# A change to a kernel

A Trainium2 kernel in raw Bass. Each change is traced through the code before it is run; then its result is given, and at the end why.

## The inputs

From the reference program:

~~~python
kernel_name = 'mk_dlrm_tower_d1_rec_r8_26dd7d'
~~~

The reference program's inputs, by name, type and shape:

~~~text
r_dense_features: float32 [512, 128]
ids: int32 [512, 26]
tbl_0: float32 [1250, 128]
tbl_1: float32 [1250, 128]
tbl_2: float32 [12500, 128]
tbl_3: float32 [1000, 128]
tbl_4: float32 [1000, 128]
tbl_5: float32 [1250, 128]
tbl_6: float32 [125000, 128]
tbl_7: float32 [1250, 128]
tbl_8: float32 [1000, 128]
tbl_9: float32 [1250, 128]
tbl_10: float32 [1000, 128]
tbl_11: float32 [1000, 128]
tbl_12: float32 [1250, 128]
tbl_13: float32 [12500, 128]
tbl_14: float32 [1000, 128]
tbl_15: float32 [1250, 128]
tbl_16: float32 [12500, 128]
tbl_17: float32 [1000, 128]
tbl_18: float32 [12500, 128]
tbl_19: float32 [1000, 128]
tbl_20: float32 [1000, 128]
tbl_21: float32 [12500, 128]
tbl_22: float32 [12500, 128]
tbl_23: float32 [12500, 128]
tbl_24: float32 [1000, 128]
tbl_25: float32 [1000, 128]
W_top1: float32 [607, 512]
b_top1: float32 [512]
W_top2: float32 [512, 256]
b_top2: float32 [256]
W_top3: float32 [256, 1]
~~~

## The kernel

This version passes the check below.

~~~python
from contextlib import ExitStack
import numpy as np
import concourse.bass as bass
from concourse import mybir
ALU = mybir.AluOpType
ACT = mybir.ActivationFunctionType
F32 = mybir.dt.float32
F32R = mybir.dt.float32r
BF16 = mybir.dt.bfloat16
I32 = mybir.dt.int32
I16 = mybir.dt.int16
P = 128
B = 512
D = 128
F = 26
N = F + 1
NPAD = 32
RUN = 4
TILES = B // P
BANK = 512
H1, H2 = 512, 256
M1, M2 = H1 // P, H2 // P
ONEHOT_TABLES = [4, 10, 11, 19, 20, 24, 25, 3, 8, 14, 0]
VP = 125
CHUNKS = [8] * 10 + [10]
CH = max(CHUNKS)
SIZES = sorted(set(CHUNKS))
FIRST_COLUMN = {c: sum(x + 1 for x in SIZES if x < c) for c in SIZES}
ROW_COLUMNS = sum(c + 1 for c in SIZES)
BEFORE_TABLE = [sum(c - 1 for c in CHUNKS[:h]) for h in range(len(CHUNKS))]
VP_A = VP // 16 * 16
NOH = len(ONEHOT_TABLES)
TABLE_RING = 4
WORK_RING = 2
ROWS_RING = 3
GATHERED = [f for f in range(F) if f not in ONEHOT_TABLES]
SOURCES = [f + 1 for f in GATHERED]
GROUPS = [(t, SOURCES[i:i + 4]) for t in range(TILES) for i in range(0, len(SOURCES), 4)]
GROUPS[-1:] = [(TILES - 1, GROUPS[-1][1][:-1]), (TILES - 1, GROUPS[-1][1][-1:])]
AFTER_LOOKUP = [[], [], [0], [], [1], [2], [], [3], [4], [], [5]]
IN_GRAM = [6, 7]
BEFORE_GRAM = [[], [10, 11]]
AT_END = [[8, 9], [12]]
LAST = [13, 14, 15, 16]
ORDER = sum(AFTER_LOOKUP, []) + IN_GRAM
for _t in range(TILES - 2):
    ORDER += BEFORE_GRAM[_t] + AT_END[_t]
ORDER += LAST
assert ORDER == list(range(len(GROUPS)))
GROUPS_UP_TO = [sum(t <= tile for t, _ in GROUPS) for tile in range(TILES)]
WARM_UP = 14
HIGH, LOW = PARTS = range(2)
TRI = 3
TRIANGLE = []
_at = 0
for _i in range(0, N, TRI):
    TRIANGLE.append((_i, N - 1 - _i, _at))
    _at += TRI * (N - 1 - _i)
ZC = -(-_at // P)
ZUSED = _at
FIRST_COPIES = sum(at < P for _, _, at in TRIANGLE)
FIRST_ROWS = FIRST_COPIES * TRI
BY_VECTOR = len(TRIANGLE) - 2
def runs(features):
    out = []
    for slot, n in enumerate(features):
        if out and out[-1][1] + out[-1][2] == n:
            out[-1][2] += 1
        else:
            out.append([slot, n, 1])
    return out
def packed_w1(w1):
    first_row = [D + sum(N - 1 - a for a in range(i)) for i in range(N)]
    packed = np.zeros((ZC * P, H1), w1.dtype)
    for i, length, at in TRIANGLE:
        for u in range(TRI):
            left = N - 1 - (i + u)
            packed[at + u * length:at + u * length + left] = w1[first_row[i + u]:first_row[i + u] + left]
    chunks = list(packed.reshape(ZC, P, H1)) + [w1[0:D], w1[w1.shape[0] - D:]]
    return np.ascontiguousarray(np.stack(chunks, axis=1))
def build(nc, dense_by_column, ids, ids_by_table, tables, w1, w2, columns, identity, table_rows, out):
    with ExitStack() as ctx:
        def sb(name, shape, dt):
            return ctx.enter_context(nc.sbuf_tensor(name, shape, dt))
        def sem(name):
            return ctx.enter_context(nc.semaphore(name))
        ident_sb = sb("ident_sb", [P, P], F32)
        row_id = sb("row_id", [P, ROW_COLUMNS], F32)
        distance = sb("distance", [VP, B], F32)
        ident = ident_sb[:, :]
        zeros = sb("zeros", [P, BANK], BF16)
        ids_sb = sb("ids_sb", [P, TILES, F], I32)
        dense_sb = sb("dense_sb", [D, B], F32)
        rows_sb = sb("rows_sb", [P, ROWS_RING, len(GATHERED), D], F32)
        xt = sb("xt", [P, B // RUN, N, RUN], F32)
        table_sb = sb("table_sb", [VP, TABLE_RING, CH * D], F32)
        parts_sb = [sb(f"part{i}_sb", [VP, WORK_RING, CH * D], F32R) for i in PARTS]
        idrow = sb("idrow", [P, TABLE_RING, B], I16)
        onehot = sb("onehot", [VP, WORK_RING, CH, B], F32R)
        zz = sb("zz", [P, N + 1, NPAD], F32)
        z = sb("z", [P, ZC * P], F32)
        zt = sb("zt", [P, 2, ZC, P], F32)
        h1 = sb("h1", [P, 2, M1, P], F32)
        h2 = sb("h2", [P, TILES, M2, P], F32)
        w1_sb = sb("w1_sb", [P, ZC + 2, H1], F32)
        w1d = sb("w1d", [P, H1], F32)
        w2_sb = sb("w2_sb", [P, M1, H2], F32)
        columns_sb = sb("columns_sb", [P, M1 + 2 * M2], F32)
        b1_sb = columns_sb[:, 0:M1]
        b2_sb = columns_sb[:, M1:M1 + M2]
        w3_sb = columns_sb[:, M1 + M2:M1 + 2 * M2]
        y_sb = sb("y_sb", [P, P], F32)
        def bank(name, banks=1):
            return ctx.enter_context(nc.psum_tensor(name, [P, banks, BANK], F32))
        ps_a = bank("ps_a", 2)
        ps_rows = bank("ps_rows", 2)
        ps_gram = bank("ps_gram", 2)
        ps_z = bank("ps_z")
        ps_h2 = bank("ps_h2")
        SPB = NPAD // 2
        ids_landed = sem("ids_landed")
        ident_landed = sem("ident_landed")
        row_id_landed = sem("row_id_landed")
        dense_landed = sem("dense_landed")
        w1_landed = sem("w1_landed")
        layers_landed = sem("layers_landed")
        idrow_landed = [sem(f"idrow_landed{i}") for i in range(TABLE_RING)]
        table_landed = [sem(f"table_landed{i}") for i in range(TABLE_RING)]
        group_landed = [sem(f"group_landed{g}") for g in range(len(GROUPS))]
        zeros_ready = sem("zeros_ready")
        gram_zeroed = sem("gram_zeroed")
        w1d_summed = sem("w1d_summed")
        onehot_ready = sem("onehot_ready")
        last_onehot_ready = sem("last_onehot_ready")
        dense_copied = sem("dense_copied")
        distance_ready = sem("distance_ready")
        part_ready = [sem(f"part{i}_ready") for i in PARTS]
        lookup_done = sem("lookup_done")
        lookup_copied = sem("lookup_copied")
        group_turned = sem("group_turned")
        group_copied = sem("group_copied")
        gram_done = sem("gram_done")
        blocks_turned = sem("blocks_turned")
        first_chunk_packed = sem("first_chunk_packed")
        triangle_packed = sem("triangle_packed")
        z_turned = sem("z_turned")
        z_copied = sem("z_copied")
        h1_done = sem("h1_done")
        h1_low_ready = sem("h1_low_ready")
        h1_high_ready = sem("h1_high_ready")
        h2_done = sem("h2_done")
        h2_ready = sem("h2_ready")
        y_done = sem("y_done")
        y_copied = sem("y_copied")
        stored = sem("stored")
        def diagonal(i, length):
            flat, step = zz[:, :, :].rearrange("p m n -> p (m n)"), NPAD + 1
            first = i * step + 1
            return flat[:, first:first + TRI * step].rearrange("p (r l) -> p r l", r=TRI)[:, :, 0:length]
        def z_bank(t, c):
            return ps_rows[:, 0, :] if t == TILES - 1 and c == 0 else ps_z[:, 0, :]
        def h2_block(t, m):
            return ps_rows[:, 1, 0:P] if t == TILES - 1 and m == M2 - 1 else ps_h2[:, 0, m * P:(m + 1) * P]
        def y_row(t):
            return ps_h2[NPAD * t:NPAD * t + 1, 0, H2:H2 + P]
        block = ctx.enter_context(nc.Block())
        @block.sync
        def _(sp):
            def load_table(h):
                s, f = h % TABLE_RING, ONEHOT_TABLES[h]
                if h >= TABLE_RING:
                    sp.wait_ge(lookup_done, h - TABLE_RING + 1)
                sp.dma_start(idrow[:, s, :], ids_by_table[h:h + 1, :].to_broadcast([P, B])).then_inc(idrow_landed[s], 16)
                n = CHUNKS[h] * D
                rows = tables[f].rearrange("(p c) d -> p (c d)", c=CHUNKS[h])
                sp.dma_start(table_sb[0:VP_A, s, 0:n], rows[0:VP_A, :]).then_inc(table_landed[s], 16)
                sp.dma_start(table_sb[VP_A:VP, s, 0:n], rows[VP_A:VP, :]).then_inc(table_landed[s], 16)
            sp.dma_start(ids_sb[:, :, :], ids).then_inc(ids_landed, 16)
            for h in range(NOH):
                load_table(h)
            sp.dma_start(w1_sb[:, :, :], w1).then_inc(w1_landed, 16)
            sp.dma_start(w2_sb[:, :, :], w2).then_inc(layers_landed, 16)
            sp.dma_start(columns_sb[:, :], columns).then_inc(layers_landed, 16)
            sp.wait_ge(y_copied, TILES)
            sp.dma_start(out.rearrange("(t p) o -> t (o p)", p=P), y_sb[0:P:NPAD, :]).then_inc(stored, 16)
            sp.wait_ge(stored, 16)
        @block.gpsimd
        def _(pool):
            pool.wait_ge(ids_landed, 16)
            for g, (t, features) in enumerate(GROUPS):
                if t >= ROWS_RING and t != GROUPS[g - 1][0]:
                    pool.wait_ge(group_turned, GROUPS_UP_TO[t - ROWS_RING])
                for n in features:
                    f = n - 1
                    pool.indirect_dma_start(
                        rows_sb[:, t % ROWS_RING, GATHERED.index(f), :], None, tables[f],
                        bass.IndirectOffsetOnAxis(ids_sb[:, t, f:f + 1], 0),
                    ).then_inc(group_landed[g], 16)
        @block.tensor
        def _(pe):
            def lookup(h):
                w, chunks = h % WORK_RING, CHUNKS[h]
                if h >= 2:
                    pe.wait_ge(lookup_copied, h - 1)
                for part in PARTS:
                    pe.wait_ge(part_ready[part], h + 1)
                    for c in range(chunks):
                        if part == HIGH and c < chunks - 1:
                            pe.wait_ge(onehot_ready, BEFORE_TABLE[h] + c + 1)
                        elif part == HIGH:
                            pe.wait_ge(last_onehot_ready, h + 1)
                        last = pe.matmul(ps_a[:, h % 2, :], parts_sb[part][:, w, c * D:(c + 1) * D],
                                         onehot[:, w, c, :], start=(part == HIGH and c == 0),
                                         stop=(part == LOW and c == chunks - 1))
                last.then_inc(lookup_done, 1)
            def turn_group(g):
                t, features = GROUPS[g]
                if g >= 2:
                    pe.wait_ge(group_copied, g - 1)
                if g == 0:
                    pe.wait_ge(ident_landed, 16)
                pe.wait_ge(group_landed[g], 16 * len(features))
                for slot, n in enumerate(features):
                    last = pe.transpose(ps_rows[:, g % 2, slot * P:(slot + 1) * P],
                                        rows_sb[:, t % ROWS_RING, GATHERED.index(n - 1), :], ident)
                last.then_inc(group_turned, 1)
            def gram(t, half):
                if half == 0:
                    pe.wait_ge(group_copied, GROUPS_UP_TO[t])
                    pe.wait_ge(lookup_copied, NOH)
                    if t == 0:
                        pe.wait_ge(dense_copied, 1)
                        pe.wait_ge(gram_zeroed, 1)
                    else:
                        pe.wait_ge(blocks_turned, t)
                for s in range(SPB):
                    for j in range(P // NPAD):
                        b = t * P + j * NPAD + half * SPB + s
                        x = xt[:, b // RUN, :, b % RUN]
                        last = pe.matmul(ps_gram[j * NPAD:j * NPAD + N, half, s * N:(s + 1) * N], x, x,
                                         start=True, stop=True)
                if half == 1:
                    last.then_inc(gram_done, 1)
            def turn_z(t, chunks):
                if t < TILES - 1:
                    pe.wait_ge(triangle_packed, t + 1)
                elif 0 in chunks:
                    pe.wait_ge(first_chunk_packed, 1)
                else:
                    pe.wait_ge(triangle_packed, t + 2)
                if t:
                    pe.wait_ge(z_copied, t)
                for c in chunks:
                    last = pe.transpose(z_bank(t, c)[:, c * P:(c + 1) * P], z[:, c * P:(c + 1) * P], ident)
                last.then_inc(z_turned, 1)
            def layer1_dense(t):
                if t == 0:
                    pe.wait_ge(w1d_summed, 1)
                    pe.wait_ge(lookup_copied, NOH)
                else:
                    pe.wait_ge(h1_low_ready, t)
                    pe.wait_ge(h1_high_ready, t)
                for m in range(M1):
                    pe.matmul(ps_a[:, m // 2, (m % 2) * P:(m % 2 + 1) * P], w1d[:, m * P:(m + 1) * P],
                              dense_sb[:, t * P:(t + 1) * P], start=(m % 2 == 0), stop=False, skip_group_check=True)
            def layer1_pairs(t, k, chunks=range(ZC)):
                if k == 0:
                    if t == 0:
                        pe.wait_ge(w1_landed, 16)
                    pe.wait_ge(z_copied, t + 1 + (t == TILES - 1 and ZC - 1 in chunks))
                for m in range(2 * k, 2 * k + 2):
                    for c in chunks:
                        last = pe.matmul(ps_a[:, k, (m % 2) * P:(m % 2 + 1) * P], w1_sb[:, c, m * P:(m + 1) * P],
                                         zt[:, t % 2, c, :], start=False, stop=(c == ZC - 1), skip_group_check=True)
                if ZC - 1 in chunks:
                    last.then_inc(h1_done, 1)
            def layer2(t, half):
                if half == 0:
                    pe.wait_ge(layers_landed, 32)
                    if t:
                        pe.wait_ge(h2_ready, M2 * t)
                pe.wait_ge(h1_high_ready if half else h1_low_ready, t + 1)
                for k in range(half * M1 // 2, (half + 1) * M1 // 2):
                    for m in range(M2):
                        last = pe.matmul(ps_h2[:, 0, m * P:(m + 1) * P], w2_sb[:, k, m * P:(m + 1) * P], h1[:, t % 2, k, :],
                                         start=(k == 0 and m == 0), stop=(k == M1 - 1), skip_group_check=True)
                if half:
                    last.then_inc(h2_done, 1)
            def layer2_last():
                t = TILES - 1
                pe.wait_ge(y_copied, t)
                for half, ready in enumerate((h1_low_ready, h1_high_ready)):
                    pe.wait_ge(ready, t + 1)
                    for m in range(M2):
                        for k in range(half * M1 // 2, (half + 1) * M1 // 2):
                            last = pe.matmul(h2_block(t, m), w2_sb[:, k, m * P:(m + 1) * P], h1[:, t % 2, k, :],
                                             start=(k == 0), stop=(k == M1 - 1))
                        if half:
                            last.then_inc(h2_done, 1)
            def layer3(tiles):
                for k in range(M2):
                    if tiles[-1] == TILES - 1:
                        pe.wait_ge(h2_ready, M2 * (TILES - 1) + k + 1)
                    elif k == 0:
                        pe.wait_ge(h2_ready, M2 * (tiles[-1] + 1))
                    for t in tiles:
                        last = pe.matmul(y_row(t), w3_sb[:, k:k + 1], h2[:, t, k, :],
                                         start=(k == 0), stop=(k == M2 - 1))
                last.then_inc(y_done, 1)
            pe.wait_ge(zeros_ready, 1)
            for _ in range(WARM_UP):
                pe.matmul(ps_z[:, 0, :], zeros[:, 0:P], zeros[:, :], start=True, stop=True)
            for h in range(NOH):
                lookup(h)
                for g in AFTER_LOOKUP[h]:
                    turn_group(g)
            for half in range(2):
                gram(0, half)
                turn_group(IN_GRAM[half])
            layer1_dense(0)
            turn_z(0, range(ZC))
            for k in range(2):
                layer1_pairs(0, k)
            for t in range(TILES - 2):
                for g in BEFORE_GRAM[t]:
                    turn_group(g)
                for half in range(2):
                    gram(t + 1, half)
                    layer2(t, half)
                for g in AT_END[t]:
                    turn_group(g)
                layer1_dense(t + 1)
                turn_z(t + 1, range(ZC))
                for k in range(2):
                    layer1_pairs(t + 1, k)
            t = TILES - 2
            for g in LAST[:-1]:
                turn_group(g)
            layer2(t, 0)
            turn_group(LAST[-1])
            layer2(t, 1)
            t = TILES - 1
            for half in range(2):
                gram(t, half)
            layer1_dense(t)
            turn_z(t, range(1))
            layer3(range(TILES - 1))
            layer1_pairs(t, 0, range(1))
            turn_z(t, range(1, ZC))
            layer1_pairs(t, 1, range(1))
            layer1_pairs(t, 0, range(1, ZC))
            layer1_pairs(t, 1, range(1, ZC))
            layer2_last()
            layer3([t])
        @block.vector
        def _(dve):
            dve.memset(zeros[:, :], 0.0).then_inc(zeros_ready, 1)
            dve.memset(ps_gram[:, :, 0:SPB * N], 0.0).then_inc(gram_zeroed, 1)
            dve.wait_ge(row_id_landed, 16)
            def prepare_lookup(h):
                s, w = h % TABLE_RING, h % WORK_RING
                dve.wait_ge(idrow_landed[s], 16 * (h // TABLE_RING + 1))
                if h >= WORK_RING:
                    dve.wait_ge(lookup_done, h - WORK_RING + 1)
                first, n = FIRST_COLUMN[CHUNKS[h]], CHUNKS[h] * D
                for c in range(CHUNKS[h] - 1):
                    dve.tensor_scalar(onehot[:, w, c, :], idrow[0:VP, s, :],
                                      row_id[0:VP, first + c:first + c + 1], None, ALU.is_equal).then_inc(onehot_ready, 1)
                dve.wait_ge(part_ready[HIGH], h + 1)
                dve.tensor_tensor(parts_sb[LOW][:, w, 0:n], table_sb[:, s, 0:n], parts_sb[HIGH][:, w, 0:n].bitcast(F32),
                                  ALU.subtract).then_inc(part_ready[LOW], 1)
            for h in range(NOH):
                prepare_lookup(h)
            dve.memset(z[:, ZUSED:], 0.0)
            dve.wait_ge(w1_landed, 16)
            dve.tensor_tensor(w1d[:, :], w1_sb[:, ZC, :], w1_sb[:, ZC + 1, :], ALU.add).then_inc(w1d_summed, 1)
            for t in range(TILES):
                dve.wait_ge(gram_done, t + 1)
                if t:
                    dve.wait_ge(triangle_packed, t)
                blocks = ps_gram[:, :, 0:SPB * N].rearrange("p k (s m) -> p m k s", m=N)
                if t < TILES - 1:
                    dve.transpose(zz[:, 0:N, :], blocks).then_inc(blocks_turned, 1)
                    dve.wait_ge(blocks_turned, t + 1)
                else:
                    dve.transpose(zz[:, 0:FIRST_ROWS, :], blocks[:, 0:FIRST_ROWS]).then_inc(blocks_turned, 1)
                    dve.transpose(zz[:, FIRST_ROWS:N, :], blocks[:, FIRST_ROWS:N]).then_inc(blocks_turned, 1)
                    dve.wait_ge(blocks_turned, t + 2)
                if t:
                    dve.wait_ge(z_turned, t)
                for i, length, at in TRIANGLE if t < TILES - 1 else TRIANGLE[FIRST_COPIES:BY_VECTOR]:
                    last = dve.tensor_copy(
                        z[:, at:at + TRI * length].rearrange("p (r l) -> p r l", r=TRI),
                        diagonal(i, length))
                last.then_inc(triangle_packed, 1)
                dve.wait_ge(h1_done, 2 * (t + 1))
                if t == 0:
                    dve.wait_ge(layers_landed, 32)
                if t >= 2:
                    dve.wait_ge(h2_done, t - 1)
                for m in range(M1 // 2, M1):
                    last = dve.tensor_scalar(h1[:, t % 2, m, :], ps_a[:, 1, (m % 2) * P:(m % 2 + 1) * P],
                                             b1_sb[:, m:m + 1], 0.0, ALU.add, ALU.max)
                last.then_inc(h1_high_ready, 1)
        @block.scalar
        def _(act):
            def round_table(h):
                s, w = h % TABLE_RING, h % WORK_RING
                act.wait_ge(table_landed[s], 32 * (h // TABLE_RING + 1))
                if h >= WORK_RING:
                    act.wait_ge(lookup_done, h - WORK_RING + 1)
                n = CHUNKS[h] * D
                act.copy(parts_sb[HIGH][:, w, 0:n], table_sb[:, s, 0:n]).then_inc(part_ready[HIGH], 1)
            def last_onehot(h):
                s, w = h % TABLE_RING, h % WORK_RING
                negated = FIRST_COLUMN[CHUNKS[h]] + CHUNKS[h]
                act.wait_ge(idrow_landed[s], 16 * (h // TABLE_RING + 1))
                if h:
                    act.wait_ge(last_onehot_ready, h)
                act.activation(distance[:, :], idrow[0:VP, s, :], ACT.Abs, bias=row_id[0:VP, negated:negated + 1]) \
                   .then_inc(distance_ready, 1)
                if h >= WORK_RING:
                    act.wait_ge(lookup_done, h - WORK_RING + 1)
                act.wait_ge(distance_ready, h + 1)
                act.activation(onehot[:, w, CHUNKS[h] - 1, :], distance[:, :], ACT.Relu, bias=1.0, scale=-1.0) \
                   .then_inc(last_onehot_ready, 1)
            def copy_lookup(h):
                act.wait_ge(lookup_done, h + 1)
                act.copy(xt[:, :, ONEHOT_TABLES[h] + 1, :],
                         ps_a[:, h % 2, :].rearrange("p (q r) -> p q r", r=RUN)).then_inc(lookup_copied, 1)
            def copy_group(g):
                t, features = GROUPS[g]
                act.wait_ge(group_turned, g + 1)
                for slot, n, count in runs(features):
                    last = act.copy(
                        xt[:, t * P // RUN:(t + 1) * P // RUN, n:n + count, :].rearrange("p q n r -> p n q r"),
                        ps_rows[:, g % 2, slot * P:(slot + count) * P].rearrange("p (n q r) -> p n q r", n=count, r=RUN))
                last.then_inc(group_copied, 1)
            def pack_triangle(copies, turned, packed):
                act.wait_ge(blocks_turned, turned)
                act.wait_ge(z_turned, TILES - 1)
                for i, length, at in copies:
                    last = act.copy(z[:, at:at + TRI * length].rearrange("p (r l) -> p r l", r=TRI),
                                    diagonal(i, length))
                last.then_inc(packed, 1)
            def copy_z(t, chunks=range(ZC)):
                first, count = chunks[0], len(chunks)
                act.wait_ge(z_turned, t + 1 + (first > 0))
                if t >= 2:
                    act.wait_ge(h1_done, 2 * (t - 1))
                act.copy(zt[:, t % 2, first:first + count, :],
                         z_bank(t, first)[:, first * P:(first + count) * P].rearrange("p (c b) -> p c b", c=count)) \
                   .then_inc(z_copied, 1)
            def relu1_low(t):
                act.wait_ge(h1_done, 2 * t + 1)
                if t == 0:
                    act.wait_ge(layers_landed, 32)
                if t >= 2:
                    act.wait_ge(h2_done, t - 1)
                for m in range(M1 // 2):
                    last = act.activation(h1[:, t % 2, m, :], ps_a[:, 0, m * P:(m + 1) * P], ACT.Relu, bias=b1_sb[:, m:m + 1])
                last.then_inc(h1_low_ready, 1)
            def relu2(t):
                for m in range(M2):
                    act.wait_ge(h2_done, t + 1 + (m if t == TILES - 1 else 0))
                    act.activation(h2[:, t, m, :], h2_block(t, m), ACT.Relu, bias=b2_sb[:, m:m + 1]) \
                       .then_inc(h2_ready, 1)
            def copy_y(t):
                act.wait_ge(y_done, 2 if t == TILES - 1 else 1)
                act.copy(y_sb[NPAD * t:NPAD * t + 1, :], y_row(t)).then_inc(y_copied, 1)
            act.dma_start(row_id[:, :], table_rows).then_inc(row_id_landed, 16)
            act.dma_start(dense_sb[:, :], dense_by_column).then_inc(dense_landed, 16)
            act.dma_start(ident_sb[:, :], identity).then_inc(ident_landed, 16)
            act.wait_ge(row_id_landed, 16)
            for h in range(WORK_RING):
                last_onehot(h)
                round_table(h)
            act.wait_ge(dense_landed, 16)
            act.copy(xt[:, :, 0, :], dense_sb[:, :].rearrange("p (q r) -> p q r", r=RUN)).then_inc(dense_copied, 1)
            for h in range(NOH):
                copy_lookup(h)
                if h + WORK_RING < NOH:
                    round_table(h + WORK_RING)
                    last_onehot(h + WORK_RING)
                for g in AFTER_LOOKUP[h]:
                    copy_group(g)
            for g in IN_GRAM:
                copy_group(g)
            copy_z(0)
            for t in range(TILES - 2):
                relu1_low(t)
                for g in BEFORE_GRAM[t]:
                    copy_group(g)
                relu2(t)
                for g in AT_END[t]:
                    copy_group(g)
                copy_z(t + 1)
            t = TILES - 2
            relu1_low(t)
            for g in LAST:
                copy_group(g)
            relu2(t)
            pack_triangle(TRIANGLE[:FIRST_COPIES], TILES, first_chunk_packed)
            copy_z(t + 1, range(1))
            pack_triangle(TRIANGLE[BY_VECTOR:], TILES + 1, triangle_packed)
            copy_z(t + 1, range(1, ZC))
            for t in range(TILES - 1):
                copy_y(t)
            t = TILES - 1
            relu1_low(t)
            relu2(t)
            copy_y(t)
_INPUTS = [f"tbl_{f}" for f in range(F)]
def kernel(**inputs):
    import concourse.bacc as bacc
    from concourse.bass_utils import run_bass_kernel_spmd
    nc = bacc.Bacc("TRN2", target_bir_lowering=False, num_devices=1)
    arrays = {name: np.ascontiguousarray(inputs[name]) for name in _INPUTS}
    arrays["dense_by_column"] = np.ascontiguousarray(np.asarray(inputs["r_dense_features"]).T)
    ids = np.asarray(inputs["ids"])
    arrays["ids_by_table"] = np.ascontiguousarray(ids.T[ONEHOT_TABLES].astype(np.int16))
    arrays["ids"] = np.ascontiguousarray(ids.reshape(TILES, P, F).transpose(1, 0, 2))
    arrays["w1"] = packed_w1(np.asarray(inputs["W_top1"]))
    arrays["w2"] = np.ascontiguousarray(np.asarray(inputs["W_top2"]).reshape(M1, P, H2).transpose(1, 0, 2))
    b1, b2, w3 = (np.asarray(inputs[name]) for name in ("b_top1", "b_top2", "W_top3"))
    arrays["columns"] = np.ascontiguousarray(
        np.concatenate([b1.reshape(M1, P).T, b2.reshape(M2, P).T, w3.reshape(M2, P).T], axis=1))
    arrays["identity"] = np.eye(P, dtype=np.float32)
    columns = []
    for c in SIZES:
        rows = np.arange(P * c, dtype=np.float32).reshape(P, c)
        columns += [rows, -rows[:, c - 1:]]
    arrays["table_rows"] = np.ascontiguousarray(np.concatenate(columns, axis=1))
    a = {name: nc.dram_tensor(name, x.shape, mybir.dt.from_np(x.dtype), kind="ExternalInput").ap()
         for name, x in arrays.items()}
    out = nc.dram_tensor("y", (B, 1), F32, kind="ExternalOutput").ap()
    build(nc, a["dense_by_column"], a["ids"], a["ids_by_table"], [a[f"tbl_{f}"] for f in range(F)],
          a["w1"], a["w2"], a["columns"], a["identity"], a["table_rows"], out)
    result = run_bass_kernel_spmd(nc, [arrays], core_ids=[0])
    return result.results[0]["y"]
~~~

## The check

Each version is built for the chip and then run in the instruction-level simulator with its race detector on. The run must end, and the outputs must be finite and agree with the reference within bounds. A version can fail by a data race, a semaphore race, a deadlock, NaN or inf, wrong values, a read of memory that it has not written, or a refusal by the build. The simulator fills memory that was never written with NaN and refuses most reads of bytes that still belong to an earlier tile.

## Change 1, to the kernel above

~~~diff
--- before.py
+++ after.py
@@ -49,6 +49,8 @@
 assert ORDER == list(range(len(GROUPS)))
 GROUPS_UP_TO = [sum(t <= tile for t, _ in GROUPS) for tile in range(TILES)]
 WARM_UP = 14
+KEPT_BUSY = [16, 10, 10]
+BUSY_COLUMNS = B
 HIGH, LOW = PARTS = range(2)
 TRI = 3
 TRIANGLE = []
@@ -97,6 +99,7 @@
         parts_sb = [sb(f"part{i}_sb", [VP, WORK_RING, CH * D], F32R) for i in PARTS]
         idrow = sb("idrow", [P, TABLE_RING, B], I16)
         onehot = sb("onehot", [VP, WORK_RING, CH, B], F32R)
+        unread = sb("unread", [VP, B], F32)
         zz = sb("zz", [P, N + 1, NPAD], F32)
         z = sb("z", [P, ZC * P], F32)
         zt = sb("zt", [P, 2, ZC, P], F32)
@@ -374,7 +377,13 @@
             dve.memset(z[:, ZUSED:], 0.0)
             dve.wait_ge(w1_landed, 16)
             dve.tensor_tensor(w1d[:, :], w1_sb[:, ZC, :], w1_sb[:, ZC + 1, :], ALU.add).then_inc(w1d_summed, 1)
+            def keep_busy(count):
+                for _ in range(count):
+                    dve.tensor_scalar(unread[:, 0:BUSY_COLUMNS], idrow[0:VP, (NOH - 1) % TABLE_RING, 0:BUSY_COLUMNS],
+                                      row_id[0:VP, 0:1], None, ALU.is_equal)
             for t in range(TILES):
+                if t < len(KEPT_BUSY):
+                    keep_busy(KEPT_BUSY[t])
                 dve.wait_ge(gram_done, t + 1)
                 if t:
                     dve.wait_ge(triangle_packed, t)
@@ -393,6 +402,8 @@
                         z[:, at:at + TRI * length].rearrange("p (r l) -> p r l", r=TRI),
                         diagonal(i, length))
                 last.then_inc(triangle_packed, 1)
+                if t < len(KEPT_BUSY):
+                    keep_busy(KEPT_BUSY[t] // 2)
                 dve.wait_ge(h1_done, 2 * (t + 1))
                 if t == 0:
                     dve.wait_ge(layers_landed, 32)
~~~

### Trace

1. Hunks in order.
 - Module level adds `KEPT_BUSY = [16, 10, 10]` and `BUSY_COLUMNS = B` (512).
 - SBUF gains `unread`, [125, 512] F32.
 - In the vector block, `keep_busy(count)` issues `count` `tensor_scalar` instructions. They read `idrow` slot 2 and `row_id[0:VP, 0:1]`, and write `unread[:, 0:512]`, with no increment.
 - Calls come before the `gram_done` wait for t = 0, 1, 2, and after `triangle_packed` with half the count. No PSUM bank or semaphore is added.

2. Is there space? Bytes per partition:
 - ident_sb 512, row_id 80, distance 2048, zeros 1024, ids_sb 416, dense_sb 2048: 6128.
 - rows_sb 23040, xt 55296, table_sb 20480: 104944.
 - parts 20480, idrow 4096, onehot 40960: 170480.
 - zz 3584, z 1536 (378 used, ZC = 3), zt 3072, h1 4096, h2 4096: 186864.
 - w1_sb 10240, w1d 2048, w2_sb 4096, columns_sb 32, y_sb 512: 203792.
 
 With `unread`'s 2048 the total is 205840. The Trainium skill gives about 208 KiB usable, so about 7,000 bytes remain and the allocation fits.

3. Are the operands legal? The lookup already issues `dve.tensor_scalar(onehot[:, w, c, :], idrow[0:VP, s, :], row_id[...], None, ALU.is_equal)`: int16 tensor input, fp32 pointer scalar, 4-byte output. The new call differs only in writing F32 instead of F32R. All operands start at partition 0, and the instruction has one tensor input, so the two-input quadrant hang is out of reach.

4. Are the bytes that are read written, and does anything overwrite them? `(NOH - 1) % TABLE_RING` is 10 % 4 = 2. Slot 2 is loaded for h = 2, 6, 10. `prepare_lookup(10)` waits `idrow_landed[2]` at 16 * 3 = 48, all three full loads, before the first `keep_busy`. No h = 14 exists, so no later DMA writes slot 2. `row_id` is covered by `dve.wait_ge(row_id_landed, 16)`. ScalarE only reads both.

5. Can the extra work block progress? The calls contain no waits, and no existing count changes. For t = 0 there are 16 before `gram_done` >= 1 and 8 before `h1_done` >= 2; for t = 1, 10 and 5; for t = 2, 10 and 5; t = 3 skips both. In the second call `last` has already carried `.then_inc(triangle_packed, 1)`, and h1's loop rebinds it. No cycle can arise.

6. Do neighbouring instructions share bytes with the new ones? The preceding `w1d` addition, transposes and diagonal copies touch other tensors. No engine reads `unread`, so outputs keep their values and nothing unwritten is consumed.

7. What orders the writes to `unread` among themselves? At t = 0, instruction 0 writes columns 0 to 511 of 125 partitions, and instruction 1 writes the same bytes at once. Sixteen follow one another with neither an increment nor a self-wait; in all 34 + ... corrected: 24 + 15 + 15 = 54 writes. Between groups there are waits on PE's work, but within a group nothing stands between two overlapping writes.

8. Does queue order suffice? The Trainium skill calls VectorE's queue strict FIFO and says the next op normally starts after a pipeline flush, but also that this flush is no data-visibility fence; its measured failures are reads after writes. It does not state that unsynchronised write after write is ordered.
 
 The kernel supplies a clue. Reuse of `distance` by ScalarE has `act.wait_ge(last_onehot_ready, h)`, a wait on ScalarE's own earlier instruction. Reuse of `zz` has `dve.wait_ge(triangle_packed, t)`, VectorE waiting on itself. Every rewritten VectorE buffer (`onehot`, `parts_sb[LOW]`, `zz`, `z`, `h1`) has a wait before its rewrite.
 
 The opposite clue is the warm-up: matmuls rewrite `ps_z` back to back without waits, but that is TensorE into PSUM, where matmuls complete in program order. The `z[:, ZUSED:]` memset without an increment shows later completion covering an earlier one, yet its bytes are disjoint from the copies. So there is no VectorE precedent for an unguarded rewrite.

9. Weighing. Space, operands, input lifetimes, semaphore counts and output values all hold. The single exposed place is `keep_busy`, whose second instruction rewrites `unread` while the first has nothing waiting for its completion. If the detector requires a semaphore between overlapping writes on VectorE, it reports the race at t = 0; if it accepts in-order writes, the version runs through. The self-waits around `distance` and `zz` tilt the forecast towards a data race, with real uncertainty.

Verdict before the run: it fails with a data race (chance of passing: 42 in 100).

### Result

The version failed with a data race.

~~~text
RaceCondition: Single-core race (core 0)
WRITE(unread) without proper synchronization with prior op WRITE(unread) which is DVE instruction #95, but this WRITE is only synchronized with DVE instructions through #74.
Prior Instruction I-1504 : DVE TensorScalarPtr out=[dt.float32@unread_set:[[512, 125], [1, 512]]] in=[dt.int16@idrow_set+1024:[[2048, 125], [1, 512]], dt.float32@row_id_set:[[20, 125], [1, 1]]] op0=AluOpType.is_equal reverse0=False op1=AluOpType.bypass reverse1=False apply_transpose=False is_tensor_scalar_addr=False is_scalar_tensor_tensor=False is_tensor_tensor_scan=False negate_second_output=False 
Current Instruction I-1505 : DVE TensorScalarPtr out=[dt.float32@unread_set:[[512, 125], [1, 512]]] in=[dt.int16@idrow_set+1024:[[2048, 125], [1, 512]], dt.float32@row_id_set:[[20, 125], [1, 1]]] op0=AluOpType.is_equal reverse0=False op1=AluOpType.bypass reverse1=False apply_transpose=False is_tensor_scalar_addr=False is_scalar_tensor_tensor=False is_tensor_tensor_scan=False negate_second_output=False 
~~~

## Trying a fix

Steps 7 and 9 found this fault. I-1504 (DVE #95) and I-1505 are adjacent `tensor_scalar` writes of all 512 columns of `unread` from `keep_busy`, and the latter is synchronized only through #74. A repair must complete each write before the next, also between groups.

~~~diff
--- before.py
+++ after.py
@@ -134,4 +134,5 @@
         gram_zeroed = sem("gram_zeroed")
         w1d_summed = sem("w1d_summed")
+        unread_written = sem("unread_written")
         onehot_ready = sem("onehot_ready")
         last_onehot_ready = sem("last_onehot_ready")
@@ -378,8 +379,13 @@
             dve.wait_ge(w1_landed, 16)
             dve.tensor_tensor(w1d[:, :], w1_sb[:, ZC, :], w1_sb[:, ZC + 1, :], ALU.add).then_inc(w1d_summed, 1)
+            busy_writes = 0
             def keep_busy(count):
+                nonlocal busy_writes
                 for _ in range(count):
+                    if busy_writes:
+                        dve.wait_ge(unread_written, busy_writes)
                     dve.tensor_scalar(unread[:, 0:BUSY_COLUMNS], idrow[0:VP, (NOH - 1) % TABLE_RING, 0:BUSY_COLUMNS],
-                                      row_id[0:VP, 0:1], None, ALU.is_equal)
+                                      row_id[0:VP, 0:1], None, ALU.is_equal).then_inc(unread_written, 1)
+                    busy_writes += 1
             for t in range(TILES):
                 if t < len(KEPT_BUSY):
~~~

Each of the 54 writes raises `unread_written` by one, and every write after the first waits for all earlier ones, so none overlaps an unfinished write. The running count carries over all six calls. Each wait counts only increments already issued ahead of it on VectorE, so no deadlock follows. One more semaphore is used and no more SBUF. The inputs are read after their loads, and nothing rewrites them later. A hidden second fault is the remaining, small risk. Chance of passing: 95 in 100.

The patched version passed the check.

The run confirms that the patched version passes the check; it was not run on a chip. The patch cures the reported race with a real order: all 54 busy writes stay, and each after the first waits for the one before, across the six calls. What it gives up is issuing the writes of a group with no wait between them. No other place needs mending.

## Why change 1 failed

By the message, a VectorE write over bytes of an earlier one needs a wait or an explicit drain that shows its completion; queue order does not count. Before the change, VectorE's rewrites stood behind waits.

On a chip this pair would do no harm by the printed code: nothing reads `unread`, and every trip writes the same comparison of the same settled inputs. Only the checker objects. Chip behaviour was not run.

The trace in hindsight. The forecast was right. Step 7 found the pair, and step 8 weighed it by noting that the Trainium skill calls the flush no data-visibility fence and that the kernel's VectorE rewrites stand behind waits. The recount agrees: 205840 bytes with about 7,000 left, slot 2 at 48, and 24 + 15 + 15 = 54 busy writes, the last after a slip that step 7 corrected itself. Step 8 left open whether in-order writes on VectorE satisfy the detector, so step 9 leaned on the code's habits; the message settles that they do not. Step 7 named the waits between groups without following them: the `h1_done` wait between a tile's second group and the next tile's first rests on `triangle_packed`, which is raised before that second group, so it orders none of its writes. The patch's running count covers that place too. Space and operand legality in steps 2 and 3 are borne out by the run reaching this pair and by the patched version, which keeps both.

To carry over. When VectorE instructions write the same bytes again, check that each rewrite stands behind an explicit drain or a wait that is passed only after the previous write has completed, even if nothing reads the buffer. The increment may be on that write, or on something ordered after it; this checker does not accept queue order alone.
